# A change to a kernel

A Trainium2 kernel in raw Bass. Each change is traced through the code before it is run; then its result is given, and at the end why.

## The inputs

From the reference program:

~~~python
kernel_name = 'mk_conv_attn_hybrid_d2_conv_nchw256_r2_79b051'
~~~

The reference program's inputs, by name, type and shape:

~~~text
x: float32 [16, 128, 32, 32]
L0_conv_dw0_w: float32 [128, 1, 3, 3]
L0_conv_dw0_bn: float32 [4, 128]
L0_conv_ffn0_w1: float32 [256, 128]
L0_conv_ffn0_bn1: float32 [4, 256]
L0_conv_ffn0_w2: float32 [128, 256]
L0_conv_ffn0_bn2: float32 [4, 128]
L0_conv_qkv_w: float32 [4, 64, 32]
L0_conv_qkv_bn: float32 [4, 4, 64]
L0_conv_qdw_w: float32 [64, 1, 5, 5]
L0_conv_qdw_bn: float32 [4, 64]
L0_conv_attn_bias: float32 [4, 49]
L0_conv_proj_w: float32 [128, 128]
L0_conv_proj_bn: float32 [4, 128]
L0_conv_dw1_w: float32 [128, 1, 3, 3]
L0_conv_dw1_bn: float32 [4, 128]
L0_conv_ffn1_w1: float32 [256, 128]
L0_conv_ffn1_bn1: float32 [4, 256]
L0_conv_ffn1_w2: float32 [128, 256]
L0_conv_ffn1_bn2: float32 [4, 128]
L1_attn_ln_gamma: float32 [128]
L1_attn_ln_beta: float32 [128]
L1_attn_Wq: float32 [128, 128]
L1_attn_bq: float32 [128]
L1_attn_Wk: float32 [128, 128]
L1_attn_bk: float32 [128]
L1_attn_Wv: float32 [128, 128]
L1_attn_bv: float32 [128]
L1_attn_Wpos: float32 [128, 128]
L1_attn_u_bias: float32 [4, 32]
L1_attn_v_bias: float32 [4, 32]
L1_attn_Wout: float32 [128, 128]
L1_attn_bout: float32 [128]
L1_ffn_Wg: float32 [128, 8]
L1_ffn_bg: float32 [8]
L1_ffn_W1: float32 [8, 128, 512]
L1_ffn_b1: float32 [8, 512]
L1_ffn_W2: float32 [8, 512, 128]
L1_ffn_b2: float32 [8, 128]
~~~

## The kernel

This version passes the check below. Parts that the changes do not touch are left out, as marked.

~~~python
from contextlib import ExitStack
import numpy as np
import concourse.bass as bass
from concourse import mybir
F32 = mybir.dt.float32
F32R = mybir.dt.float32r
ALU = mybir.AluOpType
ACT = mybir.ActivationFunctionType
AX = mybir.AxisListType
C = 128
T = 1024
P = 128
TT = T // P
HALF = 512
E = 8
HID = 512
MC = HID // P
class Chain:
    def __init__(self, sem, per):
        self.sem, self.per = sem, per
    def begin(self, eng, n):
        self.eng, self.base, self.k = eng, n * self.per, 0
    def step(self, instruction):
        instruction.then_inc(self.sem, 1)
        self.k += 1
        self.eng.wait_ge(self.sem, self.base + self.k)
    def end(self):
        assert self.k == self.per, (self.k, self.per)
def flat(ap):
    return ap.rearrange("p a b -> p (a b)")
def raw(ap):
    return ap.bitcast(F32)
def col_bcast(stat, n):
    return stat.unsqueeze(2).to_broadcast([stat.shape[0], stat.shape[1], n])
def twice(ap):
# ... lines 36 to 43 stand in the diff
        def sb(name, shape, dt=F32):
            return ctx.enter_context(nc.sbuf_tensor("moe_" + name, shape, dt))
        def sem(name):
            return ctx.enter_context(nc.semaphore("moe_" + name))
        def psum(name, shape):
            return ctx.enter_context(nc.psum_tensor("moe_" + name, shape, F32))
        ident = sb("ident", [P, P])
        lower = sb("lower", [P, E * E])
# ... lines 52 to 65 stand in the diff
        sq = sb("sq", [P, TT, C])
        total, mean, var, rstd = (sb(s, [P, TT]) for s in ("total", "mean", "var", "rstd"))
        xnh = [sb(f"xnh{k}", [P, T], F32R) for k in range(2)]
        xnl = [sb(f"xnl{k}", [P, T], F32R) for k in range(2)]
        logit = sb("logit", [P, TT, E])
        diff = sb("diff", [P, TT, E])
        above = sb("above", [P, TT, E, E])
        equal = sb("equal", [P, TT, E, E])
        rank = sb("rank", [P, TT * E])
        best = sb("best", [P, TT])
# ... lines 76 to 82 stand in the diff
        logit_ps = psum("logit_ps", [P, HALF])
        hid_ps = psum("hid_ps", [P, NH, HALF])
        out_ps = psum("out_ps", [P, 2, HALF])
        turn = flat(turn_ps[:])
        turn_tiles = turn.rearrange("p (t c) -> p t c", t=TT)
        logit_tiles = logit_ps[:, 0:TT * E].rearrange("p (t e) -> p t e", t=TT)
        w1_loaded, weights_loaded, w1_used = sem("w1_loaded"), sem("weights_loaded"), sem("w1_used")
        weights_split, consts_set = sem("weights_split"), sem("consts_set")
        x_loaded, x_turned, centred, squared = sem("x_loaded"), sem("x_turned"), sem("centred"), sem("squared")
        var_ready, rstd_ready, normed, norm_turned = sem("var_ready"), sem("rstd_ready"), sem("normed"), sem("norm_turned")
        high_ready, low_ready, logits_ready = sem("high_ready"), sem("low_ready"), sem("logits_ready")
# ... lines 94 to 116 stand in the diff
            sp.dma_start(ident[:], ident_dram).then_inc(weights_loaded, 16)
            sp.dma_start(lower[:], lower_dram).then_inc(weights_loaded, 16)
            sp.dma_start(wgf[:], wg).then_inc(weights_loaded, 16)
# ... lines 120 to 131 stand in the diff
                sp.dma_start(gate_rows[n], gateT[k][:]).then_inc(rows_stored, 16)
                sp.wait_ge(rows_stored, 16 * n + 16)
                if first:
                    for e in range(E):
# ... lines 136 to 162 stand in the diff
                act.wait_ge(centred, n + 1)
                act.activation(flat(sq[:]), flat(xc[:]), ACT.Square).then_inc(squared, 1)
            def high(n, k, first):
                act.wait_ge(norm_turned, n + 1)
# ... lines 167 to 186 stand in the diff
                dve.wait_ge(w1_loaded, 16 * (e + 1))
# ... lines 188 to 196 stand in the diff
                dve.wait_ge(x_turned, n + 1)
# ... lines 198 to 208 stand in the diff
            def low(n, k, first):
                dve.wait_ge(norm_turned, n + 1)
                dve.wait_ge(high_ready, n + 1)
                dve.tensor_tensor(xnl[k][:], turn, raw(xnh[k][:]), ALU.subtract).then_inc(low_ready, 1)
            def gating(n, k, first):
                gate_chain.begin(dve, n)
                dve.wait_ge(logits_ready, n + 1)
                gate_chain.step(dve.tensor_tensor(logit[:], logit_tiles, bgb[:].unsqueeze(1).to_broadcast([P, TT, E]), ALU.add))
                other = logit[:].unsqueeze(2).to_broadcast([P, TT, E, E])
                own = logit[:].unsqueeze(3).to_broadcast([P, TT, E, E])
                dve.tensor_tensor(above[:], other, own, ALU.is_gt)
                gate_chain.step(dve.tensor_tensor(equal[:], other, own, ALU.is_equal))
                pairs = equal[:].rearrange("p t e f -> p t (e f)")
                gate_chain.step(dve.tensor_tensor(pairs, pairs, lower[:].unsqueeze(1).to_broadcast([P, TT, E * E]), ALU.mult))
                gate_chain.step(dve.tensor_tensor(above[:], above[:], equal[:], ALU.add))
# ... lines 224 to 229 stand in the diff
                gate_chain.step(dve.reciprocal(mean[:], total[:]))
# ... lines 231 to 257 stand in the diff
                pe.wait_ge(x_loaded, 16 * n + 16)
                if not first:
                    pe.wait_ge(gateT_ready, n)
                for t in range(TT):
                    last = pe.transpose(turn[:, t * P:(t + 1) * P], x[k][:, t * P:(t + 1) * P], ident[:])
                last.then_inc(x_turned, 1)
            def turn_norm(n, k, first):
                pe.wait_ge(normed, n + 1)
                for t in range(TT):
                    last = pe.transpose(turn[:, t * P:(t + 1) * P], xc[:, t, :], ident[:])
                last.then_inc(norm_turned, 1)
            def logits(n, k, first):
                pe.wait_ge(high_ready, n + 1)
                pe.wait_ge(low_ready, n + 1)
                if not first:
                    pe.wait_ge(gates_ready, n)
                for t in range(TT):
                    cols = slice(t * P, (t + 1) * P)
                    for j, (a, w) in enumerate(((xnh[k], wgh), (xnh[k], wgl), (xnl[k], wgh))):
                        last = pe.matmul(logit_ps[:, t * E:(t + 1) * E], a[:, cols], w[:], start=(j == 0), stop=(j == 2))
                last.then_inc(logits_ready, 1)
            def turn_gates(n, k, first):
                pe.wait_ge(gates_ready, n + 1)
                for t in range(TT):
# ... lines 282 to 292 stand in the diff
                    rows = slice(m * P, (m + 1) * P)
                    pe.wait_ge(gelu_done, CHUNKS * n + max(g - NH + 1, 0))
                    for j, (w, a) in enumerate(((w1h, xnh[k]), (w1l, xnh[k]), (w1h, xnl[k]))):
                        last = pe.matmul(hid_ps[:, g % NH, :], w[:, e, rows], a[:, part], start=(j == 0), stop=(j == 2))
# ... lines 297 to 318 stand in the diff
BAND = P + 2
NEG = -1e30
def band_of_keys(i):
    return (max(i * P - 2, 0), (i + 1) * P)
def band_of_queries(i):
    return (i * P, min((i + 1) * P + 2, T))
def attention_phase(nc, NB, x_dram, y_dram, gamma, beta, w_qkv, bq, bk, bv, u_bias, v_bias, pos_stack, pos_t,
                    w_out, b_out, ident_dram, rot_dram, keys_dram, masks_dram, heads_dram):
    SCALE = 1.0 / float(np.sqrt(C))
    with ExitStack() as ctx:
        def sb(name, shape, dt=F32):
            return ctx.enter_context(nc.sbuf_tensor("att_" + name, shape, dt))
        def sem(name):
            return ctx.enter_context(nc.semaphore("att_" + name))
# ... lines 333 to 349 left out
        minus_half = sb("minus_half", [P, TT])
        x, y = sb("x", [P, T]), sb("y", [P, T])
        xc = sb("xc", [P, TT, C])
        sq = sb("sq", [P, TT, C])
        total, mean, var, rstd = (sb(s, [P, TT]) for s in ("total", "mean", "var", "rstd"))
        z = flat(sq[:])
# ... lines 356 to 360 left out
        vals = sb("vals", [P, TT, HEADS, 3, DH], F32R)
# ... lines 362 to 365 left out
        neg_max = sb("neg_max", [P, TT])
# ... lines 367 to 376 left out
        values_in_scratch = scratch[:, 0:T].rearrange("p (t h d) -> p t h d", t=TT, h=HEADS)
        scratch_tiles = scratch[:, 0:T].rearrange("p (t c) -> p t c", t=TT)
        consts_set, loaded, staged, split_step, setup_ps, setup_step = (
            sem(s) for s in ("consts_set", "loaded", "staged", "split_step", "setup_ps", "setup_step"))
        keys_staged = sem("keys_staged")
        x_loaded, squared, var_ready, rstd_ready, normed = (
            sem(s) for s in ("x_loaded", "squared", "var_ready", "rstd_ready", "normed"))
        z_high, q_high, k_high = sem("z_high"), sem("q_high"), sem("k_high")
        z_low, q_low, k_low = sem("z_low"), sem("q_low"), sem("k_low")
        stack_loaded = [sem(f"stack{h}_loaded") for h in range(HEADS)]
# ... lines 387 to 389 left out
        sums_done, sums_read, context_ready, y_loaded, stored, values_high = (
            sem(s) for s in ("sums_done", "sums_read", "context_ready", "y_loaded", "stored", "values_high"))
# ... lines 392 to 396 left out
        before = {0: ["R0"], 1: ["R1"], 2: ["M1"], 3: ["M2"], 4: ["M3"], 5: ["M4"], 6: ["M6"], 7: ["X"]}
        after = {1: ["M0"], 5: ["M5"], 6: ["M7"]}
        image_items = {(0, 1): "V", (0, 3): "TX", (1, 0): "O", (1, 3): "TN", (2, 0): "Q", (2, 2): "K"}
        first_items = ["TX", "TN", "Q", "K", "R0", "R1"] + [f"M{i}" for i in range(TT)] + ["X"]
# ... lines 401 to 407 left out
        OF_NEXT_IMAGE = ("TX", "TN", "Q", "K")
        FIRST = len(first_items)
        def is_first(n):
            return isinstance(n, int) and n == 0
        def is_last(n):
            return isinstance(n, int) and n == NB - 1
        def number_of(n, name, h=None):
            ahead = order[:order.index((name, h))]
            if is_first(n):
                return FIRST + sum(other != "O" for other, _ in ahead)
            if is_last(n):
                ahead = [other for other in ahead if other[0] not in OF_NEXT_IMAGE]
            return FIRST - 1 + len(order) * n + len(ahead)
        def prepared_number(n, name):
            return first_items.index(name) if is_first(n) else number_of(n - 1, name)
        left_out = len(OF_NEXT_IMAGE) + 2 + TT + 1
        LAST_O = FIRST - 1 + len(order) * NB - left_out
        def image_loop(eng, prologue, step):
            for number, item in enumerate(first_items):
                prologue(item, number)
            def image(n):
                number = number_of(n, *order[0])
                for h in range(HEADS):
                    for i in range(STEPS):
                        placed = []
                        for names in (before[i], after.get(i, []) + ([image_items[h, i]] if (h, i) in image_items else [])):
                            numbered = []
                            for name in names:
                                by_head = name not in ("V", "O") + OF_NEXT_IMAGE
                                if is_last(n) and (name in OF_NEXT_IMAGE or (by_head and h == HEADS - 1)):
                                    continue
                                if is_first(n) and name == "O":
                                    continue
                                image_of = n - 1 if name == "O" else n + 1 if name in OF_NEXT_IMAGE or (by_head and h == HEADS - 1) else n
                                numbered.append((name, number, image_of, (h + 1) % HEADS))
                                number = number + 1
                            placed.append(numbered)
                        step(n, h, i, *placed)
            image(0)
            if NB > 2:
                with eng.Fori(1, NB - 1) as n:
                    image(n)
            image(NB - 1)
        @block.sync
        def _(sp):
# ... lines 453 to 457 left out
            sp.dma_start(flat(xc[0:3 * DH, :, :]), pos_stack).then_inc(loaded, 16)
# ... lines 459 to 465 left out
            def load_stack(h):
                rows = slice(h * DH, (h + 1) * DH)
                for j, (a, b) in enumerate(((qh, kh), (ql, kh), (qh, kl))):
                    to = slice(j * DH, (j + 1) * DH)
                    sp.dma_start(raw(qs[to, h, :]), raw(a[rows, :])).then_inc(stack_loaded[h], 16)
                    sp.dma_start(raw(ks[to, h, :]), raw(b[rows, :])).then_inc(stack_loaded[h], 16)
            sp.dma_start(x[:], x_dram[0]).then_inc(x_loaded, 16)
# ... lines 473 to 476 left out
            def image(n):
                if not is_last(n):
                    sp.wait_ge(scratch_filled, prepared_number(n, "TX") + 1)
                    sp.dma_start(x[:], x_dram[n + 1]).then_inc(x_loaded, 16)
                if not is_first(n):
# ... lines 482 to 484 left out
                    sp.dma_start(y_dram[n - 1], y[:]).then_inc(stored, 16)
                    sp.wait_ge(stored, 16 * n)
                sp.dma_start(y[:], x_dram[n]).then_inc(y_loaded, 16)
# ... lines 488 to 494 left out
            if NB > 2:
                with sp.Fori(1, NB - 1) as n:
# ... lines 497 to 499 left out
            sp.dma_start(y_dram[NB - 1], y[:]).then_inc(stored, 16)
            sp.wait_ge(stored, 16 * NB)
        @block.gpsimd
        def _(pool):
            pool.memset(minus_half[:], -0.5).then_inc(consts_set, 1)
            pool.memset(raw(vals[:, :, :, 1, :]), 1.0).then_inc(consts_set, 1)
            pool.wait_ge(consts_set, 2)
            pool.memset(raw(ks[3 * DH:3 * DH + 1, :, :]), 1.0).then_inc(consts_set, 1)
            pool.wait_ge(consts_set, 3)
            for j in range(2):
                pool.memset(raw(rot_h[j][:, T:T + 2]), 0.0).then_inc(consts_set, 1)
                pool.memset(raw(rot_l[j][:, T:T + 2]), 0.0).then_inc(consts_set, 1)
            pool.wait_ge(consts_set, 7)
            def rstd_of(n):
                pool.wait_ge(var_ready, n + 1)
                pool.tensor_tensor(rstd[:], var[:], minus_half[:], ALU.pow).then_inc(rstd_ready, 1)
# ... lines 516 to 518 left out
            def rest_of(J, i):
                w = i % 2
                pool.wait_ge(high_done, J + 1)
                pool.tensor_tensor(weights_l[w][:], weights[w][:, 0:T], raw(weights_h[w][:]), ALU.subtract).then_inc(weights_ready, 1)
            def step(n, h, i, before, after):
# ... lines 524 to 527 left out
                pool.tensor_tensor(w[:, a:b], w[:, a:b], w[:, T:T + b - a], ALU.add).then_inc(band_step, 1)
                pool.wait_ge(band_step, J + 1)
                pool.tensor_tensor(w[:, a:b], w[:, a:b], w[:, T + b - a:T + 2 * (b - a)], ALU.add).then_inc(band_done, 1)
# ... lines 531 to 534 left out
            image_loop(pool, prologue, step)
            rest_of(HEADS * STEPS * NB - 1, STEPS - 1)
        @block.scalar
        def _(act):
            act.wait_ge(loaded, 17 * 16)
            act.wait_ge(setup_step, 5)
            act.wait_ge(consts_set, 7)
            def consume(item, number, image, head):
# ... lines 543 to 546 left out
                elif item == "TN":
                    act.activation(z, scratch[:, 0:T], ACT.Identity, bias=vec[:, 1:2], scale=vec[:, 0:1]).then_inc(scratch_read, 1)
                elif item == "Q":
                    act.activation(qk[:], scratch[:, 0:T], ACT.Identity, bias=bias_q[:]).then_inc(scratch_read, 1)
                elif item == "K":
                    act.wait_ge(q_low, image + 1)
                    act.activation(qk[:], scratch[:, 0:T], ACT.Identity, bias=vec[:, 3:4]).then_inc(scratch_read, 1)
            def square(n):
                act.wait_ge(scratch_read, prepared_number(n, "TX") + 1)
                act.activation(flat(sq[:]), flat(xc[:]), ACT.Square).then_inc(squared, 1)
            def prologue(item, number):
                consume(item, number, 0, 0)
                if item == "TX":
                    square(0)
# ... lines 561 to 572 left out
            def step(n, h, i, before, after):
# ... lines 574 to 579 left out
                act.activation(weights[i % 2][:, 0:width], score_ps[:, 0:width], ACT.Exp, scale=SCALE).then_inc(exps_done, 1)
# ... lines 581 to 588 left out
                if (h, i) == (0, 4) and not is_last(n):
                    square(n + 1)
            image_loop(act, prologue, step)
# ... lines 592 to 594 left out
        def _(dve):
            dve.wait_ge(loaded, 17 * 16)
            dve.tensor_copy(identr[:], ident[:])
            dve.tensor_copy(flat(masks[:]), context[:, 0:6 * BAND])
            dve.tensor_copy(wh[:], sq[:, 0:3, :]).then_inc(split_step, 1)
            dve.wait_ge(split_step, 1)
            dve.tensor_tensor(wl[:], sq[:, 0:3, :], raw(wh[:]), ALU.subtract).then_inc(split_step, 1)
            pos_flat = posw[:].rearrange("p h s c -> p (h s c)")
            part_flat = zh
            source = flat(xc[0:3 * DH, :, :])
            low_rows = slice(2 * DH, 3 * DH)
# ... lines 606 to 608 left out
            dve.tensor_tensor(pos_flat[low_rows, :], source[low_rows, :], raw(part_flat[low_rows, :]), ALU.subtract).then_inc(split_step, 1)
            dve.wait_ge(keys_staged, 32)
            for j, source_of in enumerate((qk, y)):
                dve.tensor_copy(keys_h[:, j, :], source_of[:]).then_inc(split_step, 1)
                dve.wait_ge(split_step, 5 + j)
                dve.tensor_tensor(keys_l[:, j, :], source_of[:], raw(keys_h[:, j, :]), ALU.subtract).then_inc(setup_step, 1)
            dve.tensor_scalar(v_less_u[:], head_of[:], vec[:, 6:7], None, ALU.mult).then_inc(split_step, 1)
            dve.tensor_scalar(mask_u[:], head_of[:], vec[:, 5:6], None, ALU.mult).then_inc(split_step, 1)
            dve.wait_ge(split_step, 8)
            dve.tensor_tensor(v_less_u[:], v_less_u[:], mask_u[:], ALU.subtract).then_inc(setup_step, 1)
            dve.tensor_tensor(bias_q[:], vec[:, 2:3], vec[:, 5:6], ALU.add).then_inc(setup_step, 1)
            dve.wait_ge(setup_ps, 1)
            dve.tensor_copy(flat(pos_bias[:]), scratch[:, 0:2 * HEADS])
            dve.tensor_tensor(bias_out[:], scratch[:, 2 * HEADS:2 * HEADS + 1], vec[:, 7:8], ALU.add).then_inc(setup_step, 1)
            dve.wait_ge(setup_step, 5)
            def rotate(half, number, image, head):
                part = slice(half * HALF, (half + 1) * HALF)
                rot_chain.begin(dve, 2 * (HEADS * image + head) + half)
                dve.wait_ge(scratch_filled, number + 1)
                dve.scalar_tensor_tensor(turned[:, 0, :], scratch[:, 0:HALF], pos_bias[:, 0, head:head + 1], cos_t[:, part], ALU.add, ALU.mult)
                ins = dve.scalar_tensor_tensor(turned[:, 1, :], scratch[:, HALF:2 * HALF], pos_bias[:, 1, head:head + 1], sin_t[:, part], ALU.add, ALU.mult)
                ins.then_inc(scratch_read, 1)
                dve.wait_ge(scratch_read, number + 1)
                rot_chain.step(dve.tensor_tensor(rotated_f[:], turned[:, 0, :], turned[:, 1, :], ALU.add))
                rot_chain.step(dve.tensor_copy(rot_h[head % 2][:, part], rotated_f[:]))
                rot_chain.step(dve.tensor_tensor(rot_l[head % 2][:, part], rotated_f[:], raw(rot_h[head % 2][:, part]), ALU.subtract))
                rot_chain.end()
            def consume(item, number, image, head):
                if item[0] == "R":
                    rotate(int(item[1]), number, image, head)
                elif item[0] == "M":
# ... lines 640 to 643 left out
                elif item == "TX":
                    norm_chain.begin(dve, image)
                    dve.wait_ge(scratch_filled, number + 1)
                    norm_chain.step(dve.tensor_reduce(total[:], scratch_tiles, AX.X, ALU.add))
                    norm_chain.step(dve.tensor_scalar(mean[:], total[:], 1.0 / C, None, ALU.mult))
                    dve.tensor_tensor(xc[:], scratch_tiles, col_bcast(mean[:], C), ALU.subtract).then_inc(scratch_read, 1)
                elif item == "X":
                    dve.wait_ge(scratch_filled, number + 1)
                    dve.tensor_copy(qs[3 * DH:3 * DH + 1, head, :], scratch[0:1, 0:T]).then_inc(scratch_read, 1)
                elif item == "V":
                    dve.wait_ge(values_high, image + 1)
                    dve.tensor_tensor(vals[:, :, :, 2, :], values_in_scratch, raw(vals[:, :, :, 0, :]), ALU.subtract).then_inc(scratch_read, 1)
                elif item == "O":
                    dve.wait_ge(scratch_filled, number + 1)
                    dve.wait_ge(y_loaded, 16 * image + 16)
                    dve.scalar_tensor_tensor(y[:], scratch[:, 0:T], bias_out[:], y[:], ALU.add, ALU.add).then_inc(scratch_read, 1)
            def variance(n):
                dve.wait_ge(squared, n + 1)
                norm_chain.step(dve.tensor_reduce(total[:], sq[:], AX.X, ALU.add))
                norm_chain.end()
                dve.tensor_scalar(var[:], total[:], (1.0 + 1e-5) / C, 1e-10, ALU.mult, ALU.add).then_inc(var_ready, 1)
            def normalise(n):
                dve.wait_ge(rstd_ready, n + 1)
                dve.tensor_tensor(xc[:], xc[:], col_bcast(rstd[:], C), ALU.mult).then_inc(normed, 1)
            def split_z(n):
# ... lines 669 to 671 left out
                dve.tensor_tensor(zl[:], z, raw(zh[:]), ALU.subtract).then_inc(z_low, 1)
            def split_q(n):
# ... lines 674 to 678 left out
                dve.tensor_tensor(ql[:], qk[:], raw(qh[:]), ALU.subtract).then_inc(q_low, 1)
            def split_k(n):
# ... lines 681 to 683 left out
                dve.tensor_tensor(kl[:], qk[:], raw(kh[:]), ALU.subtract).then_inc(k_low, 1)
            def divide_sums(hh, h, stage):
                low = slice(DH, 2 * DH)
                if stage == 0:
                    context_chain.begin(dve, hh)
                    dve.wait_ge(sums_read, hh + 1)
                    context_chain.step(dve.transpose(flat(by_block[low, :, :]), sums[low, :]))
                    context_chain.step(dve.reciprocal(recip[low, :], by_block[low, :, 0]))
                elif stage == 1:
                    context_chain.step(dve.tensor_copy(by_block[low, :, :], col_bcast(recip[low, :], DH)))
                    dve.transpose(recip_all[:], flat(by_block[low, :, :])).then_inc(turned_back, 1)
                elif stage == 2:
                    context_chain.step(dve.tensor_tensor(sums_rest[:], sums_rest[:], sums[0:DH, :], ALU.add))
                    context_chain.end()
                else:
                    dve.wait_ge(turned_back, hh + 1)
                    dve.tensor_tensor(context[h * DH:(h + 1) * DH, :], sums_rest[:], recip_all[:], ALU.mult).then_inc(context_ready, 1)
            def prologue(item, number):
                consume(item, number, 0, 0)
                if item == "TX":
                    variance(0)
                    normalise(0)
                elif item == "TN":
                    split_z(0)
                elif item == "Q":
                    split_q(0)
                elif item == "K":
                    split_k(0)
            later = {(0, 5): variance, (0, 7): normalise, (1, 4): split_z, (2, 1): split_q, (2, 3): split_k}
# ... lines 713 to 721 left out
            image_loop(dve, prologue, step)
# ... lines 723 to 726 left out
        def _(pe):
# ... lines 728 to 733 left out
            pe.wait_ge(consts_set, 7)
            def total_up(bank_of, products):
                first, last = {}, {}
                for j, (a, b, _, _) in enumerate(products):
                    first.setdefault(a // HALF, j)
                    last[a // HALF] = j
                for j, (a, b, left, right) in enumerate(products):
                    ins = pe.matmul(bank_of[:, a:b], left, right, start=(first[a // HALF] == j), stop=(last[a // HALF] == j),
# ... lines 742 to 748 left out
            def scores(h, i):
                keys = slice(i * P, (i + 1) * P)
# ... lines 751 to 769 left out
            def maxima(h, i):
                tile = slice(i * P, (i + 1) * P)
                after_tile = slice(i * P + 1, (i + 1) * P + 1)
# ... lines 773 to 787 left out
            def fill(item, number, image, head):
                pe.wait_ge(scratch_read, number)
                if item == "TX":
                    pe.wait_ge(x_loaded, 16 * image + 16)
                    for t in range(TT):
                        last = pe.transpose(scratch[:, t * P:(t + 1) * P], x[:, t * P:(t + 1) * P], ident[:])
                elif item == "TN":
                    pe.wait_ge(normed, image + 1)
                    for t in range(TT):
                        last = pe.transpose(scratch[:, t * P:(t + 1) * P], xc[:, t, :], ident[:])
                elif item in ("Q", "K"):
# ... lines 799 to 802 left out
                elif item == "V":
                    last = total_up(scratch, [(t * P, (t + 1) * P, b[:, t * P:(t + 1) * P], a[:, 2, :])
                                              for a, b in ((wh, zh), (wl, zh), (wh, zl)) for t in range(TT)])
                elif item[0] == "R":
                    part = slice(int(item[1]) * HALF, (int(item[1]) + 1) * HALF)
                    pe.wait_ge(stack_loaded[head], 96 * (image + 1))
                    last = total_up(scratch, [(s * HALF, (s + 1) * HALF, posw[:, head, s, :], qs[0:3 * DH, head, part])
# ... lines 810 to 863 left out
WS = 7
NW = 5
WIN = WS * WS
WINDOWS = NW * NW
SLOTS = (WINDOWS + 1) // 2
# ... lines 869 to 874 left out
def conv_phase(nc, NB, x_dram, y_dram, bn_dram, taps_dram, qtaps_dram, ffn_in_dram, ffn_out_dram, qk_dram, v_dram,
               proj_dram, bias_dram, group_dram, ident_dram):
    with ExitStack() as ctx:
        def sb(name, shape, dt=F32):
            return ctx.enter_context(nc.sbuf_tensor("conv_" + name, shape, dt))
        def sem(name):
            return ctx.enter_context(nc.semaphore("conv_" + name))
# ... lines 882 to 921 left out
        x_loaded, moments_ready, gvar_ready, grstd_ready, xp_ready, x1_ready = (
            sem(s) for s in ("x_loaded", "moments_ready", "gvar_ready", "grstd_ready", "xp_ready", "x1_ready"))
        x2_ready, xw_ready, q_ready, shifted, exps_ready = (
            sem(s) for s in ("x2_ready", "xw_ready", "q_ready", "shifted", "exps_ready"))
        x3_ready, x4_ready, xo_loaded, y_step, y_ready, stored = (
            sem(s) for s in ("x3_ready", "x4_ready", "xo_loaded", "y_step", "y_ready", "stored"))
# ... lines 928 to 957 left out
        def image_loop(eng, prologue, turn, epilogue):
            prologue()
            turn(0)
            if NB > 2:
                with eng.Fori(1, NB - 1) as n:
                    turn(n)
            turn(NB - 1)
            epilogue()
# ... lines 966 to 973 left out
        def _(sp):
# ... lines 975 to 978 left out
            sp.dma_start(x[:], x_dram[0]).then_inc(x_loaded, 16)
            def store(n):
                sp.wait_ge(y_ready, n + 1)
                sp.dma_start(y_dram[n], y[:]).then_inc(stored, 16)
            def turn(n):
                if not is_last(n):
                    sp.wait_ge(xp_ready, n + 1)
                    sp.dma_start(x[:], x_dram[n + 1]).then_inc(x_loaded, 16)
                if not is_first(n):
                    store(n - 1)
                sp.dma_start(xo[:], x_dram[n]).then_inc(xo_loaded, 16)
            image_loop(sp, lambda: None, turn, lambda: store(NB - 1))
            sp.wait_ge(stored, 16 * NB)
        def used(eng, where):
            eng.wait_ge(tile_used[where[0]], where[1] + 1)
        def filled(eng, where):
            eng.wait_ge(tile_filled[where[0]], where[1] + 1)
# ... lines 996 to 1000 left out
        def _(pool):
# ... lines 1002 to 1004 left out
            pool.tensor_tensor(root[:], root[:], minus_half[:], ALU.pow).then_inc(root_ready, 1)
            def group_root(n):
                pool.wait_ge(gvar_ready, n + 1)
                pool.tensor_tensor(grstd[:], gvar[:], minus_half[:, 0:1], ALU.pow).then_inc(grstd_ready, 1)
            def add_branch(n):
# ... lines 1010 to 1012 left out
                pool.tensor_tensor(x2[:, 0:SIDE, 0:SIDE], image(branch), image(x1), ALU.add).then_inc(x2_ready, 1)
            def add_last(n):
                used(pool, last_ffn(n, "F1c"))
                if not is_first(n):
                    pool.wait_ge(stored, 16 * n)
                pool.tensor_tensor(y[:], branch4[:], x4[:], ALU.add).then_inc(y_step, 1)
                pool.wait_ge(y_step, n + 1)
                pool.wait_ge(xo_loaded, 16 * n + 16)
                pool.tensor_tensor(y[:], y[:], xo[:], ALU.add).then_inc(y_ready, 1)
# ... lines 1022 to 1033 left out
        def _(act):
# ... lines 1035 to 1057 left out
            def turn(n):
# ... lines 1059 to 1080 left out
                for v in range(2):
                    at = place(n, f"V{v}")
                    filled(act, at)
                    first, k = 16 * v, min(16, WINDOWS - 16 * v)
# ... lines 1085 to 1092 left out
                act.activation(prob[:, :, :, 0:WIN], score[:].rearrange("p s (h m) -> p s h m", h=HEADS), ACT.Exp).then_inc(exps_ready, 1)
                for j in range(4):
# ... lines 1095 to 1097 left out
                    act.activation(flat(probT[:, 8 * j:8 * j + k, :]), tile[at[0]][:, 0:k * P], ACT.Copy).then_inc(tile_used[at[0]], 1)
# ... lines 1099 to 1113 left out
        def _(dve):
# ... lines 1115 to 1117 left out
            dve.tensor_scalar(root[:], bnp[:, 3, :], EPS, None, ALU.add).then_inc(fold_step, 1)
            dve.wait_ge(root_ready, 1)
            dve.tensor_tensor(scale[:], bnp[:, 0, :], root[:], ALU.mult).then_inc(fold_step, 1)
            dve.wait_ge(fold_step, 2)
            dve.tensor_tensor(shift[:], bnp[:, 2, :], scale[:], ALU.mult).then_inc(fold_step, 1)
            dve.wait_ge(fold_step, 3)
            dve.tensor_tensor(shift[:], bnp[:, 1, :], shift[:], ALU.subtract).then_inc(fold_step, 1)
            for j, name in enumerate(("dw0", "dw1")):
                dve.tensor_scalar(taps[:, j, :], taps[:, j, :], col(scale, name), None, ALU.mult).then_inc(fold_step, 1)
            dve.wait_ge(fold_step, 6)
            dve.tensor_scalar(taps[:, :, 4:5], taps[:, :, 4:5], 1.0, None, ALU.add).then_inc(fold_step, 1)
            dve.tensor_scalar(qtaps[:], qtaps[:], col(scale, "qdw"), None, ALU.mult).then_inc(fold_step, 1)
# ... lines 1130 to 1147 left out
            def moments_of(n):
                moment_chain.begin(dve, n)
                dve.wait_ge(x_loaded, 16 * n + 16)
# ... lines 1151 to 1159 left out
                dve.tensor_reduce(parts[:, 1:2], squares[:], AX.X, ALU.add).then_inc(moments_ready, 1)
            def group_norm(n):
# ... lines 1162 to 1168 left out
                dve.tensor_scalar(gvar[:], gsq[:, 1:2], EPS, None, ALU.add).then_inc(gvar_ready, 1)
# ... lines 1170 to 1172 left out
                dve.tensor_scalar(xp[:, 1:SIDE + 1, 1:SIDE + 1], image(x), grstd[:], gshift[:, 0:1], ALU.mult, ALU.add).then_inc(xp_ready, 1)
# ... lines 1174 to 1177 left out
            def turn(n):
# ... lines 1179 to 1196 left out
                dve.tensor_tensor(by_head, by_head, col_bcast(most[:], WIN), ALU.subtract).then_inc(shifted, 1)
# ... lines 1198 to 1209 left out
                for row in range(NW):
                    k = min(WS, SIDE - row * WS)
                    for first, windows, width in ((0, NW - 1, WS), (NW - 1, 1, SIDE - (NW - 1) * WS)):
                        def cut(t, border):
                            part = t[:, border + row * WS:border + row * WS + k, border + first * WS:border + first * WS + windows * width]
                            return part.rearrange("p r (w c) -> p r w c", w=windows)
                        w = row * NW + first
                        add = projected[:, w:w + windows, :].rearrange("p w (r c) -> p r w c", r=WS)[:, 0:k, :, 0:width]
# ... lines 1218 to 1228 left out
        def _(pe):
# ... lines 1230 to 1260 left out
            def by_windows(to, products):
                begun = set()
                for w, first, count, slot in products:
                    while count:
# ... lines 1265 to 1268 left out
                        first, slot, count = first + k, slot + k, count - k
# ... lines 1270 to 1273 left out
            def turn(n):
# ... lines 1275 to 1278 left out
                for g in range(2):
                    at = place(n, f"K{g}")
                    first = SLOTS * g
# ... lines 1282 to 1422 left out
    NB = v["x"].shape[0]
# ... lines 1424 to 1442 left out
~~~

## The check

Each version is built for the chip and then run in the instruction-level simulator with its race detector on. The run must end, and the outputs must be finite and agree with the reference within bounds. A version can fail by a data race, a semaphore race, a deadlock, NaN or inf, wrong values, a read of memory that it has not written, or a refusal by the build. The simulator fills memory that was never written with NaN and refuses most reads of bytes that still belong to an earlier tile. The race detector takes semaphore waits and drains, with what follows from them, as order. Queue order serves between TensorE's matmuls and transposes, except in the row-tile case below; on another engine it does not order a compute instruction's write after an earlier compute instruction's read, whatever the distance. It also counts as data races, when nothing orders them, two engines on one PSUM bank and 32-partition quadrant, reads included; two matmuls from different row tiles of one tiling mode into one bank and quadrant; and two Pool instructions in which different Q7 cores both read or both write the same 16 partitions, the cores being counted from each operand's start partition. A wait on an engine's compute instruction covers its earlier compute instructions. Most reads of SBUF or PSUM bytes last written under another tensor's name are refused, padding included.

## Change 1, to the kernel above

~~~diff
--- before.py
+++ after.py
@@ -36,8 +36,9 @@
     return ap.unsqueeze(1).broadcast_to((ap.shape[0], 2, ap.shape[1]))
 def moe_phase(nc, NB, x_dram, out_dram, wg, bg, w1, b1, w2, b2, ident_dram, lower_dram):
     gate_rows = nc.dram_tensor("gate_rows", [NB, E, T], F32, kind="Internal").ap()
-    LAG = 2
-    NH, NS = 3, 2 * MC
+    LAG = MC
+    NH, NF, NS = 3, MC, 2 * MC
+    AFTER = 2 * MC
     GROUPS = 2 + 2 * E
     CHUNKS = 2 * E * MC
     with ExitStack() as ctx:
@@ -52,14 +53,14 @@
         w1f = sb("w1f", [P, HID])
         w1h = sb("w1h", [P, E, HID], F32R)
         w1l = sb("w1l", [P, E, HID], F32R)
-        w2s = sb("w2s", [P, E, MC, C])
+        w2h = sb("w2h", [P, E, MC, C], F32R)
+        w2l = sb("w2l", [P, E, MC, C], F32R)
         wgf = sb("wgf", [P, E])
         wgh = sb("wgh", [P, E], F32R)
         wgl = sb("wgl", [P, E], F32R)
         bgb = sb("bgb", [P, E])
         b1s = sb("b1s", [P, E, MC])
         b2s = sb("b2s", [E, C])
-        euler = sb("euler", [P, TT * E])
         minus_half = sb("minus_half", [P, TT])
         x = [sb(f"x{k}", [P, T]) for k in range(2)]
         xc = sb("xc", [P, TT, C])
@@ -76,7 +77,10 @@
         gate = sb("gate", [P, TT, E])
         gateT = [sb(f"gateT{k}", [E, T]) for k in range(2)]
         gate_all = sb("gate_all", [P, E, T])
-        hid = sb("hid", [P, NS, HALF])
+        w2s = gate_all[:, 0:MC, :].rearrange("p m (e c) -> p e m c", e=E)
+        hid = sb("hid", [P, NF, HALF])
+        hidh = sb("hidh", [P, NS, HALF], F32R)
+        hidl = sb("hidl", [P, NS, HALF], F32R)
         scaled = sb("scaled", [P, HALF])
         acc = [sb(f"acc{k}", [P, T]) for k in range(2)]
         turn_ps = psum("turn_ps", [P, 2, HALF])
@@ -94,23 +98,33 @@
         diff_ready, exp_ready, gates_ready = sem("diff_ready"), sem("exp_ready"), sem("gates_ready")
         gates_turned, gateT_ready, rows_stored = sem("gates_turned"), sem("gateT_ready"), sem("rows_stored")
         gate_spread = [sem(f"gate{e}_spread") for e in range(E)]
-        hid_done, gelu_done = sem("hid_done"), sem("gelu_done")
+        hid_done, gelu_done, hid_high = sem("hid_done"), sem("gelu_done"), sem("hid_high")
+        rest_by_pool, rest_by_vector = sem("rest_by_pool"), sem("rest_by_vector")
         out_done, out_used = sem("out_done"), sem("out_used")
-        stored = [sem(f"stored{k}") for k in range(2)]
+        stored = sem("stored")
         norm_chain = Chain(sem("norm_step"), 3)
         gate_chain = Chain(sem("gate_step"), 9)
         summed = sem("summed")
         block = ctx.enter_context(nc.Block())
+        def wait_rest(eng, n, g):
+            q, m = divmod(g, MC)
+            if m == MC - 1:
+                eng.wait_ge(rest_by_vector, 2 * E * n + q + 1)
+            else:
+                eng.wait_ge(rest_by_pool, 2 * E * (MC - 1) * n + (MC - 1) * q + m + 1)
         def image_loop(eng, pieces, run):
             for at in sorted(pieces):
                 pieces[at](0, 0, True)
             def ahead(n, k):
                 return lambda at: pieces[at](n, k, False) if at in pieces else None
+            run(0, 0, ahead(1, 1))
+            if NB > 4:
+                with eng.Fori(1, NB - 4, 2) as n:
+                    run(n, 1, ahead(n + 1, 0))
+                    run(n + 1, 0, ahead(n + 2, 1))
             if NB > 2:
-                with eng.Fori(0, NB - 2, 2) as n:
-                    run(n, 0, ahead(n + 1, 1))
-                    run(n + 1, 1, ahead(n + 2, 0))
-            run(NB - 2, 0, ahead(NB - 1, 1))
+                run(NB - 3, 1, ahead(NB - 2, 0))
+                run(NB - 2, 0, ahead(NB - 1, 1))
             run(NB - 1, 1, lambda at: None)
         @block.sync
         def _(sp):
@@ -120,12 +134,13 @@
             sp.dma_start(bgb[:], bg.partition_broadcast(P)).then_inc(weights_loaded, 16)
             sp.dma_start(b2s[:], b2).then_inc(weights_loaded, 16)
             sp.dma_start(b1s[:], b1).then_inc(weights_loaded, 16)
-            sp.dma_start(w2s[:], w2.rearrange("e (m p) c -> p e m c", p=P)).then_inc(weights_loaded, 16)
+            for m in range(MC):
+                sp.dma_start(w2s[:, :, m, :], w2[:, m * P:(m + 1) * P, :].rearrange("e p c -> p e c")).then_inc(weights_loaded, 16)
             for e in range(E):
                 if e:
                     sp.wait_ge(w1_used, e)
                 sp.dma_start(w1f[:], w1[e]).then_inc(w1_loaded, 16)
-            def load(n, k, first):
+            def load(n, k):
                 sp.dma_start(x[k][:], x_dram[n]).then_inc(x_loaded, 16)
             def store_rows(n, k, first):
                 sp.wait_ge(gateT_ready, n + 1)
@@ -136,27 +151,39 @@
                         sp.dma_start(gate_all[:, e, :], gate_rows[n, e].partition_broadcast(P)).then_inc(gate_spread[e], 16)
             def run(n, k, ahead):
                 more = not (isinstance(n, int) and n == NB - 1)
+                if not (isinstance(n, int) and n >= NB - 2):
+                    sp.wait_ge(out_used, GROUPS * n + 2)
+                    load(n + 2, k)
                 ahead(0)
-                ahead(1)
                 for e in range(E if more else 0):
+                    if e == 0 and not (isinstance(n, int) and n == 0):
+                        sp.wait_ge(stored, 16 * n)
                     sp.wait_ge(out_used, GROUPS * n + 2 + 2 * e + 2)
                     sp.dma_start(gate_all[:, e, :], gate_rows[n + 1, e].partition_broadcast(P)).then_inc(gate_spread[e], 16)
                 sp.wait_ge(summed, 2 * E * (n + 1))
-                sp.dma_start(out_dram[n], acc[k][:]).then_inc(stored[k], 16)
-            image_loop(sp, {0: load, 1: store_rows}, run)
-            for k in range(2):
-                sp.wait_ge(stored[k], 16 * (NB // 2))
+                sp.dma_start(out_dram[n], acc[k][:]).then_inc(stored, 16)
+            load(0, 0)
+            load(1, 1)
+            image_loop(sp, {0: store_rows}, run)
+            sp.wait_ge(stored, 16 * NB)
         @block.gpsimd
         def _(pool):
-            pool.memset(euler[:], float(np.e)).then_inc(consts_set, 1)
             pool.memset(minus_half[:], -0.5).then_inc(consts_set, 1)
-            pool.wait_ge(consts_set, 2)
+            pool.wait_ge(consts_set, 1)
             def powers(n, k, first):
                 pool.wait_ge(var_ready, n + 1)
                 pool.tensor_tensor(rstd[:], var[:], minus_half[:], ALU.pow).then_inc(rstd_ready, 1)
-                pool.wait_ge(diff_ready, n + 1)
-                pool.tensor_tensor(flat(gate[:]), euler[:], flat(diff[:]), ALU.pow).then_inc(exp_ready, 1)
-            image_loop(pool, {0: powers}, lambda n, k, ahead: ahead(0))
+            def run(n, k, ahead):
+                for g in range(CHUNKS):
+                    if g % MC < MC - 1:
+                        pool.wait_ge(hid_high, CHUNKS * n + g + 1)
+                        if g < NS:
+                            pool.wait_ge(out_done, GROUPS * n)
+                        else:
+                            pool.wait_ge(out_done, GROUPS * n + 2 + g // MC - 1)
+                        pool.tensor_tensor(hidl[:, g % NS, :], hid[:, g % NF, :], raw(hidh[:, g % NS, :]), ALU.subtract).then_inc(rest_by_pool, 1)
+                    ahead(g)
+            image_loop(pool, {15: powers}, run)
         @block.scalar
         def _(act):
             def square(n, k, first):
@@ -167,20 +194,23 @@
                 act.activation(xnh[k][:], turn, ACT.Copy).then_inc(high_ready, 1)
             def gates(n, k, first):
                 act.wait_ge(gates_turned, n + 1)
-                if not first:
-                    act.wait_ge(rows_stored, 16 * (n - 1))
                 act.activation(gateT[k][:], turn[0:E, :], ACT.Copy).then_inc(gateT_ready, 1)
             def run(n, k, ahead):
                 for g in range(CHUNKS):
                     e, m = g // (2 * MC), g % MC
                     act.wait_ge(hid_done, CHUNKS * n + g + 1)
-                    if g % MC == 0:
-                        act.wait_ge(out_done, GROUPS * n + (g // MC + 1 if g >= NS else 0))
-                    act.activation(hid[:, g % NS, :], hid_ps[:, g % NH, :], ACT.Gelu,
+                    if g >= NF:
+                        wait_rest(act, n, g - NF)
+                    elif not (isinstance(n, int) and n == 0):
+                        wait_rest(act, n - 1, CHUNKS + g - NF)
+                    act.activation(hid[:, g % NF, :], hid_ps[:, g % NH, :], ACT.Gelu,
                                    bias=b1s[:, e, m:m + 1]).then_inc(gelu_done, 1)
                     ahead(g)
-            act.wait_ge(weights_loaded, 7 * 16)
-            image_loop(act, {10: square, 28: high, 50: gates}, run)
+            def weigh(n, k, first):
+                act.wait_ge(diff_ready, n + 1)
+                act.activation(flat(gate[:]), flat(diff[:]), ACT.Exp).then_inc(exp_ready, 1)
+            act.wait_ge(weights_loaded, (6 + MC) * 16)
+            image_loop(act, {10: square, 28: high, 44: weigh, 58: gates}, run)
         @block.vector
         def _(dve):
             for e in range(E):
@@ -188,9 +218,11 @@
                 dve.tensor_copy(w1h[:, e, :], w1f[:]).then_inc(weights_split, 1)
                 dve.wait_ge(weights_split, e + 1)
                 dve.tensor_tensor(w1l[:, e, :], w1f[:], raw(w1h[:, e, :]), ALU.subtract).then_inc(w1_used, 1)
-            dve.wait_ge(weights_loaded, 7 * 16)
+            dve.wait_ge(weights_loaded, (6 + MC) * 16)
             dve.tensor_copy(wgh[:], wgf[:]).then_inc(weights_split, 1)
-            dve.wait_ge(weights_split, E + 1)
+            dve.tensor_copy(w2h[:], w2s).then_inc(weights_split, 1)
+            dve.wait_ge(weights_split, E + 2)
+            dve.tensor_tensor(w2l[:], w2s, raw(w2h[:]), ALU.subtract)
             dve.tensor_tensor(wgl[:], wgf[:], raw(wgh[:]), ALU.subtract).then_inc(weights_split, 1)
             def centre(n, k, first):
                 norm_chain.begin(dve, n)
@@ -198,11 +230,12 @@
                 norm_chain.step(dve.tensor_reduce(total[:], turn_tiles, AX.X, ALU.add))
                 norm_chain.step(dve.tensor_scalar(mean[:], total[:], 1.0 / C, None, ALU.mult))
                 dve.tensor_tensor(xc[:], turn_tiles, col_bcast(mean[:], C), ALU.subtract).then_inc(centred, 1)
-            def normalise(n, k, first):
+            def variance(n, k, first):
                 dve.wait_ge(squared, n + 1)
                 norm_chain.step(dve.tensor_reduce(total[:], sq[:], AX.X, ALU.add))
                 norm_chain.end()
                 dve.tensor_scalar(var[:], total[:], 1.0 / C, 1e-5, ALU.mult, ALU.add).then_inc(var_ready, 1)
+            def normalise(n, k, first):
                 dve.wait_ge(rstd_ready, n + 1)
                 dve.wait_ge(centred, n + 1)
                 dve.tensor_tensor(xc[:], xc[:], col_bcast(rstd[:], C), ALU.mult).then_inc(normed, 1)
@@ -224,6 +257,7 @@
                 dve.tensor_reduce(rank[:], above[:].rearrange("p t e f -> p (t e) f"), AX.X, ALU.add)
                 gate_chain.step(dve.tensor_reduce(best[:], logit[:], AX.X, ALU.max))
                 dve.tensor_tensor(diff[:], logit[:], col_bcast(best[:], E), ALU.subtract).then_inc(diff_ready, 1)
+            def gate_of_best(n, k, first):
                 dve.wait_ge(exp_ready, n + 1)
                 gate_chain.step(dve.scalar_tensor_tensor(flat(gate[:]), rank[:], 1.5, flat(gate[:]), ALU.is_lt, ALU.mult))
                 gate_chain.step(dve.tensor_reduce(total[:], gate[:], AX.X, ALU.add))
@@ -231,27 +265,44 @@
                 gate_chain.step(dve.tensor_tensor(gate[:], gate[:], col_bcast(mean[:], E), ALU.mult))
                 gate_chain.end()
                 dve.tensor_copy(logit[:], gate[:]).then_inc(gates_ready, 1)
-            def run(n, k, ahead):
-                dve.wait_ge(stored[k], 8 * n if k == 0 else 8 * (n - 1))
+            def split_hidden(n, g):
+                q, m = divmod(g, MC)
+                dve.wait_ge(gelu_done, CHUNKS * n + g + 1)
+                if m == 0:
+                    dve.wait_ge(out_done, GROUPS * n + (2 + q - 1 if q >= 2 else 0))
+                dve.tensor_copy(hidh[:, g % NS, :], hid[:, g % NF, :]).then_inc(hid_high, 1)
+                if m == MC - 1:
+                    dve.wait_ge(hid_high, CHUNKS * n + g + 1)
+                    dve.tensor_tensor(hidl[:, g % NS, :], hid[:, g % NF, :], raw(hidh[:, g % NS, :]), ALU.subtract).then_inc(rest_by_vector, 1)
+            def residual(n, k):
+                dve.wait_ge(gate_spread[0], 16 * n + 16)
                 for half in range(2):
                     part = slice(half * HALF, (half + 1) * HALF)
                     dve.wait_ge(out_done, GROUPS * n + half + 1)
                     dve.tensor_tensor(acc[k][:, part], out_ps[:, half, :], x[k][:, part], ALU.add).then_inc(out_used, 1)
-                for q in range(2 * E):
-                    e, half = divmod(q, 2)
-                    part = slice(half * HALF, (half + 1) * HALF)
-                    dve.wait_ge(out_done, GROUPS * n + 2 + q + 1)
-                    if half == 0:
-                        dve.wait_ge(gate_spread[e], 16 * n + 16)
-                    if q:
-                        dve.wait_ge(summed, 2 * E * n + q)
-                    else:
-                        dve.wait_ge(out_used, GROUPS * n + 2)
-                    dve.tensor_tensor(scaled[:], out_ps[:, half, :], gate_all[:, e, part], ALU.mult).then_inc(out_used, 1)
-                    dve.wait_ge(out_used, GROUPS * n + 2 + q + 1)
-                    dve.tensor_tensor(acc[k][:, part], acc[k][:, part], scaled[:], ALU.add).then_inc(summed, 1)
-                    ahead(q)
-            image_loop(dve, {0: centre, 3: normalise, 6: low, 8: gating}, run)
+            def add_group(n, k, q):
+                e, half = divmod(q, 2)
+                part = slice(half * HALF, (half + 1) * HALF)
+                dve.wait_ge(out_done, GROUPS * n + 2 + q + 1)
+                if half == 0:
+                    dve.wait_ge(gate_spread[e], 16 * n + 16)
+                if q:
+                    dve.wait_ge(summed, 2 * E * n + q)
+                else:
+                    dve.wait_ge(out_used, GROUPS * n + 2)
+                dve.tensor_tensor(scaled[:], out_ps[:, half, :], gate_all[:, e, part], ALU.mult).then_inc(out_used, 1)
+                dve.wait_ge(out_used, GROUPS * n + 2 + q + 1)
+                dve.tensor_tensor(acc[k][:, part], acc[k][:, part], scaled[:], ALU.add).then_inc(summed, 1)
+            def run(n, k, ahead):
+                for g in range(CHUNKS + AFTER):
+                    if g < CHUNKS:
+                        split_hidden(n, g)
+                    if g == LAG - 1:
+                        residual(n, k)
+                    if g >= AFTER and g % MC == 0:
+                        add_group(n, k, (g - AFTER) // MC)
+                    ahead(g)
+            image_loop(dve, {8: centre, 14: variance, 19: normalise, 30: low, 40: gating, 48: gate_of_best}, run)
         @block.tensor
         def _(pe):
             def turn_x(n, k, first):
@@ -282,11 +333,13 @@
                     last = pe.transpose(turn[0:E, t * P:(t + 1) * P], logit[:, t, :], ident[:])
                 last.then_inc(gates_turned, 1)
             def run(n, k, ahead):
-                pe.wait_ge(gateT_ready, n + 1)
-                for half in range(2):
-                    part = slice(half * HALF, (half + 1) * HALF)
-                    pe.wait_ge(out_used, GROUPS * n + half)
-                    pe.matmul(out_ps[:, half, :], b2s[:], gateT[k][:, part], start=True, stop=True).then_inc(out_done, 1)
+                def biases():
+                    pe.wait_ge(gateT_ready, n + 1)
+                    for half in range(2):
+                        part = slice(half * HALF, (half + 1) * HALF)
+                        if not (isinstance(n, int) and n == 0):
+                            pe.wait_ge(out_used, GROUPS * n + half - 1)
+                        pe.matmul(out_ps[:, half, :], b2s[:], gateT[k][:, part], start=True, stop=True).then_inc(out_done, 1)
                 def first_product(g):
                     e, half, m = g // (2 * MC), g // MC % 2, g % MC
                     part = slice(half * HALF, (half + 1) * HALF)
@@ -297,22 +350,27 @@
                     last.then_inc(hid_done, 1)
                 def second_product(g):
                     e, half, m = g // (2 * MC), g // MC % 2, g % MC
-                    pe.wait_ge(gelu_done, CHUNKS * n + g + 1)
+                    pe.wait_ge(hid_high, CHUNKS * n + g + 1)
                     if m == 0:
                         pe.wait_ge(out_used, GROUPS * n + 2 + g // MC - 1)
-                    last = pe.matmul(out_ps[:, half, :], w2s[:, e, m, :], hid[:, g % NS, :], start=(m == 0), stop=(m == MC - 1))
+                    pe.matmul(out_ps[:, half, :], w2h[:, e, m, :], hidh[:, g % NS, :], start=(m == 0), stop=False)
+                    pe.matmul(out_ps[:, half, :], w2l[:, e, m, :], hidh[:, g % NS, :], start=False, stop=False)
+                    wait_rest(pe, n, g)
+                    last = pe.matmul(out_ps[:, half, :], w2h[:, e, m, :], hidl[:, g % NS, :], start=False, stop=(m == MC - 1))
                     if m == MC - 1:
                         last.then_inc(out_done, 1)
                 for g in range(CHUNKS + LAG):
                     if g < CHUNKS:
                         first_product(g)
+                    if g == LAG - 1:
+                        biases()
                     if g >= LAG:
                         second_product(g - LAG)
                     ahead(g)
-            pe.wait_ge(weights_loaded, 7 * 16)
-            pe.wait_ge(weights_split, E + 2)
+            pe.wait_ge(weights_loaded, (6 + MC) * 16)
+            pe.wait_ge(weights_split, E + 3)
             pe.wait_ge(w1_used, E)
-            image_loop(pe, {4: turn_x, 26: turn_norm, 34: logits, 48: turn_gates}, run)
+            image_loop(pe, {6: turn_x, 26: turn_norm, 38: logits, 56: turn_gates}, run)
 HEADS = 4
 DH = C // HEADS
 STEPS = TT
~~~

### Trace

1. Diff inventory, in order.
- Constants: LAG 2→4, new NF=4 and AFTER=8. NH=3, NS=8, GROUPS=18 and CHUNKS=64 stay.
- Buffers: `w2s` becomes a view of `gate_all`. `w2h` and `w2l` are added and `euler` is dropped. `hid` shrinks to 4 slots. `hidh` and `hidl` have 8 slots each.
- Semaphores: `hid_high`, `rest_by_pool` and `rest_by_vector` are new. `stored` is now a single semaphore. `wait_rest` is added.
- `image_loop`: image 0 is peeled, and the loop is `Fori(1, NB - 4, 2)`.
- SP: w2 arrives by four DMAs. `load` leaves the pieces: images 0 and 1 are loaded up front, image n+2 inside run(n). The `stored` wait moves to SP.
- Pool: three of every four residual subtracts. The exponential moves to ScalarE (`weigh`).
- VectorE: w2 split, `split_hidden`, `residual`, `add_group`, and split pieces.
- TensorE: `biases` at g=3, and three products per chunk in `second_product`.

2. Space, bytes per partition.
- w1f/w1h/w1l/w2h/w2l take 2048+65536. x, xnh, xnl, gateT and acc take 5·8192=40960. xc and sq take 8192.
- gate_all takes 32768, hid 8192, hidh/hidl 32768, above/equal 4096, and scaled 2048.
- Small tensors add about 2.7 KiB. The total is near 199,400 bytes against about 212,800, so it fits. PSUM is 2+1+3+2=8 banks, unchanged.

3. Does the `w2s` view match and arrive in time? `gate_all[:, 0:MC, :]` is [128,4,1024], and e=8, c=128 gives [128,8,4,128]. Each DMA slice is [128,8,128] on both sides. The count is (6+4)·16=160, waited in full. The first `gate_all` spread follows `gateT_ready`, then TensorE work behind `weights_split >= E + 3`. That count includes `wgl`, issued after the `w2l` subtract. The view is finished with before it is overwritten.

4. `weights_split`: 8 from w1h, then wgh and w2h make E+2, the value waited before `w2l` reads `w2h`. `wgl` makes E+3. Consistent.

5. Loop coverage. NB=4: images 0, 1, 2, 3. NB=6: 0, then n=1 gives 1 and 2, then 3, 4, 5. Buffer k equals image parity throughout. The span NB-5 is not a multiple of 2. With an exclusive upper bound NB=6 makes one trip. How `Fori` tests its end is not printed.

6. `hid` slots. At g=4, `wait_rest(act, n, 0)` asks `rest_by_pool >= 48n+1`. At g=7 it asks for chunk 3: `rest_by_vector >= 16n+1`. At g=0 of image 1, chunk 60 has q=15, m=0: 45+1=46 of 48. The Pool subtract itself waits on `hid_high`, so the VectorE copy's read is covered too.

7. `hidh`/`hidl` slots. Chunk 8 (q=2) reuses slot 0 after `out_done >= 18n+3`: two biases plus group 0. q=0 and 1 wait for 18n, the whole previous image. Pool uses the same numbers. The last group, q=15, needs 18n+16, which is group 13. Correct.

8. PSUM `out_ps`. For n≥1 the biases wait for 18n-1 and 18n, which are groups 14 and 15 of the image before. Group 0 waits for 18n+1, the residual read of half 0. Each group opens with start=True and adds 11 more products before stop. Banks are handed over cleanly.

9. Is there a cycle? VectorE at g=8 wants group 0, finished by TensorE at g=7. That needs gelu 5 and rest 3, both available from VectorE's g≤7. Pieces: turn_x 6, centre 8, square 10, variance 14, powers 15, normalise 19, turn_norm 26, high 28, low 30, logits 38, gating 40, weigh 44, gate_of_best 48, turn_gates 56, gates 58. Each consumer stands later than its producer, and the main chunks between need nothing further ahead. No cycle appears.

10. Removed waits on `acc` and `gateT`. Image n's residual waits for `gate_spread[0] >= 16n+16`. That DMA is issued in run(n-1) after `stored >= 16(n-1)`, so image n-2 has been stored. The same chain carries `rows_stored` for gateT. When store n is issued, store n-1 has been awaited, except in the last run, where the only remaining wait is the total 16·NB. The single `stored` is therefore unambiguous.

11. Now `x_loaded`, whose loads moved. SP now issues:
`load(0, 0)`
`load(1, 1)`
Both run `sp.dma_start(x[k][:], x_dram[n]).then_inc(x_loaded, 16)` with nothing between. TensorE's prologue waits with `pe.wait_ge(x_loaded, 16 * n + 16)`, which is 16 for n=0, then transposes x[0]. Can anything but load 0 meet that 16? Each load gives up to sixteen separate +1s. Image 1's early completions can supply part of the count, for instance 10 from load 0 and 6 from load 1. The Trainium skill's DMA page says exactly this: two DMAs in flight on one semaphore let the wait pass before the first has landed, and completion is not FIFO per issuing engine.

12. Does another wait close it? TensorE earlier waits for `weights_loaded` 160, `weights_split` and `w1_used` 8, all of which can be met before either x load finishes. SP's first wait after `load(1, 1)` is `gateT_ready` in `store_rows`, after both are issued. Previously load(1) was `ahead(0)` of run(0), behind that prologue wait, so load 0 had been consumed. That order is gone.

13. Steady state. In run(n), SP issues load n+2 after `out_used >= 18n+2`, reached around g=3. TensorE first waits for load n+1 at piece 6 with 16(n+2). Load n+1 is not awaited before load n+2 starts, so the ambiguity recurs every image. For n=0: wait 32, with loads 1 and 2 possibly both open.

14. WAR on x[k] itself: load n+2 follows the residual read and, through biases, the transposes. Only the arrival side is loose.

15. Weighing. Buffers, slots, banks and engine order hold. The fault is the shared `x_loaded` with two loads outstanding at an intermediate wait. It is present on the first wait whatever the timing, since nothing orders load 1's increments after it. The unordered read of x[0] is its consequence. The forecast is a semaphore race at the first `x_loaded` wait.

Verdict before the run: it fails with a semaphore race (chance of passing: 10 in 100).

### Result

The version failed with a semaphore race.

~~~text
SemaphoreRace: PE (I-13705) waits for semaphore $182 moe_x_loaded >= 16, which can be met by SP (I-8165) (incremented it to 16) and also by SP (I-8166) (incremented it to 32): on hardware the wait may pass after either.
~~~

## Trying a fix

Step 11 found it: PE's wait for `moe_x_loaded` >= 16 (I-13705) can count increments of SP's load 0 (I-8165) or load 1 (I-8166). SP must await load 0 before issuing load 1 up front, and a like wait goes into `run`; early prefetch remains.

~~~diff
--- before.py
+++ after.py
@@ -154,4 +154,5 @@
                 if not (isinstance(n, int) and n >= NB - 2):
                     sp.wait_ge(out_used, GROUPS * n + 2)
+                    sp.wait_ge(x_loaded, 16 * n + 32)
                     load(n + 2, k)
                 ahead(0)
@@ -164,4 +165,5 @@
                 sp.dma_start(out_dram[n], acc[k][:]).then_inc(stored, 16)
             load(0, 0)
+            sp.wait_ge(x_loaded, 16)
             load(1, 1)
             image_loop(sp, {0: store_rows}, run)
~~~

Load 1 now follows the full 16 of load 0, and load n+2 follows 16n+32, the total of loads 0 to n+1. Every later increment is thus ordered after those that TensorE counts. Each added wait concerns a load already issued, so no cycle arises, and no semaphore or buffer is added. A second fault may still be hidden in the new slots or the peeled loop, but their counts recount correctly. Chance of passing: 85 in 100.

The patched version passed the check.

The run confirms that the reported race is closed and that no other fault shows in the check; the patched version was not run on a chip. The patch cures the fault: every load is now issued only after all earlier ones have landed in full. It gives up the overlap between two `x` loads, such as loads 0 and 1 at the start. Awaiting each load on SP is not the only cure, as "must" in the try suggests: one semaphore for each `x` buffer, with its own wait values, would keep two loads in flight. The `run` wait was not tested apart from the prologue wait. No other printed place needs mending.

## Why change 1 failed

The Trainium skill's DMA page gives the rule: a DMA's increment arrives as separate +1s from up to 16 engines, so two DMAs in flight on one semaphore can fill each other's count. Before the change, `load` was piece 0, and image 1's load followed SP's `gateT_ready` wait, which image 0's transposes precede. A chip would be exposed too: the same page reports stale partitions measured on trn2 from this pattern.

The trace in hindsight. The forecast was right, and step 11 decided it. Step 12 correctly found that SP's next wait, `gateT_ready`, comes after both loads, and the result bears out its answer that no other wait closes the pair. Step 5 left open how `Fori` tests its end; step 2's total uses an estimate for the small tensors.

To carry over. When a change prefetches a DMA earlier, check, for each wait below the running total, that every increment it does not count is ordered after the wait or after the increments it does count. If two buffers are to be in flight together and awaited one by one, each needs its own semaphore and recounted wait values. On a shared semaphore, where a wait is below the running total, each DMA that it does not count must be issued after that wait, or ordered after the increments that it does count.
